# A change to a kernel

A Trainium2 kernel in Tile for eight cores. Each change is traced through the code before it is run; then its result is given, and at the end why.

## The inputs

From the reference program:

~~~python
kernel_name = 'mk_sandwich_d1_jaxref_r8_8b87e7'
~~~

The reference program's inputs, by name, type and shape, before any split over the cores:

~~~text
L0_attn_hidden_states: bfloat16 [2, 512, 512]
L0_attn_Wq_a: bfloat16 [512, 192]
L0_attn_q_a_ln_w: bfloat16 [192]
L0_attn_Wq_b: bfloat16 [192, 6144]
L0_attn_Wkv_a: bfloat16 [512, 128]
L0_attn_kv_a_ln_w: bfloat16 [64]
L0_attn_Wkv_b: bfloat16 [64, 8192]
L0_attn_Wo: bfloat16 [4096, 512]
L0_ffn_w1q: bfloat16 [1376, 128]
L0_ffn_a1: bfloat16 [2, 512]
L0_ffn_b1: bfloat16 [1376, 2]
L0_ffn_w3q: bfloat16 [1376, 128]
L0_ffn_a3: bfloat16 [2, 512]
L0_ffn_b3: bfloat16 [1376, 2]
L0_ffn_w2q: bfloat16 [512, 344]
L0_ffn_a2: bfloat16 [2, 1376]
L0_ffn_b2: bfloat16 [512, 2]
~~~

## The kernel

This version passes the check below.

~~~python
import numpy as np
import ml_dtypes
import concourse.bass as bass
import concourse.tile as tile
from concourse import mybir
from concourse.replica_groups import get_cc_xor_peer_info
F32 = mybir.dt.float32
BF16 = mybir.dt.bfloat16
ALU = mybir.AluOpType
ACTF = mybir.ActivationFunctionType
POOL = mybir.EngineType.Pool
SP = mybir.EngineType.SP
S = 512
D = 512
HPC = 8
QR = 192
CR = 64
def input_shard_spec():
    heads = ("core_b", "hbm")
    return {
        "L0_attn_hidden_states": ("core_a", None, None),
        "L0_attn_Wq_b": (None, heads),
        "L0_attn_Wkv_b": (None, heads),
        "L0_attn_Wo": (heads, None),
    }
def _tables():
    bf = ml_dtypes.bfloat16
    inv = 1.0 / 10000.0 ** (np.arange(0, 64, 2, dtype=np.float32) / 64.0)
    fr = np.outer(np.arange(S, dtype=np.float32), inv).astype(np.float32)
    cos, sin = np.cos(fr), np.sin(fr)
    ident = np.eye(128, dtype=np.float32).astype(bf)
    cn = np.concatenate([cos, cos, -sin, sin], 1).reshape(4, 128, 128).transpose(1, 0, 2).reshape(128, 512).astype(bf)
    ct = np.concatenate([cos.T] * 4, 0)
    st = np.concatenate([-sin.T, sin.T] * 2, 0)
    cb = np.concatenate([ct, st], 1).astype(bf)
    return np.ascontiguousarray(ident), np.ascontiguousarray(cn), np.ascontiguousarray(cb)
def kernel(tc, ins, outs):
    nc = tc.nc
    hid = ins["L0_attn_hidden_states"]
    id_np, cn_np, cb_np = _tables()
    id_d = nc.inline_tensor(id_np, name="const_i")
    cn_d = nc.inline_tensor(cn_np, name="const_n")
    cb_d = nc.inline_tensor(cb_np, name="const_t")
    V, A, P, T = nc.vector, nc.scalar, nc.gpsimd, nc.tensor
    with (
        tc.sbuf_pool(name="c", bufs=1) as cp,
        tc.sbuf_pool(name="w", bufs=2) as wp,
        tc.psum_pool(name="mm", bufs=6) as mmp,
        tc.psum_pool(name="pv", bufs=2) as pvp,
    ):
        zero = cp.tile([128, D], BF16, name="zero")
        V.memset(zero[:], 0.0)
        eps = cp.tile([128, 2], F32, name="eps")
        V.memset(eps[:, 0:1], 1e-5)
        V.memset(eps[:, 1:2], 1e-6)
        def rsqrt(dst, src, which):
            A.activation(out=dst, in_=src, func=ACTF.Ln, bias=eps[:, which:which + 1])
            A.activation(out=dst, in_=dst, func=ACTF.Exp, scale=-0.5)
        def mm(shape, dt=F32):
            return mmp.tile(shape, dt, tag="mm", name="mm")
        def warm(n, rhs=None):
            rhs = zero[:] if rhs is None else rhs
            ps = mm([128, D])
            for i in range(n):
                T.matmul(ps[:], lhsT=zero[:, 0:128], rhs=rhs, start=True, stop=True)
        x = cp.tile([128, 4, D], BF16, name="x")
        hv = hid[:, :, :].rearrange("b (t p) d -> p (b t) d", p=128)
        ident_t = cp.tile([128, 128], BF16, name="ident")
        ident = ident_t[:]
        wqkv = cp.tile([128, 4, 320], BF16, name="wqkv")
        wkv = cp.tile([64, HPC, 256], BF16, name="wkv")
        wqb = cp.tile([96, 2, HPC, 192], BF16, name="wqb")
        cn = cp.tile([128, 4, 128], BF16, name="cn")
        cb = cp.tile([128, 2, S], BF16, name="cb")
        wqbc = cp.tile([128, QR], BF16, name="wqbc")
        wkbc = cp.tile([128, CR], BF16, name="wkbc")
        wo = cp.tile([128, HPC, D], BF16, name="wo")
        xown = cp.tile([128, D], BF16, name="xown")
        w1 = cp.tile([128, 4, 3, 128], BF16, name="w1")
        w3 = cp.tile([128, 4, 3, 128], BF16, name="w3")
        w2 = cp.tile([128, 4, 344], BF16, name="w2")
        b1n = cp.tile([86, 16, 2], BF16, name="b1n")
        b3n = cp.tile([86, 16, 2], BF16, name="b3n")
        a13n = cp.tile([4, D], BF16, name="a13n")
        a2n = cp.tile([2, 1376], BF16, name="a2n")
        b2n = cp.tile([128, 4, 2], BF16, name="b2n")
        wqb_v = ins["L0_attn_Wq_b"][:, :].rearrange("(c p) (h n) -> p c h n", p=96, h=HPC)
        nc.sync.dma_start(out=x[:, 0, :], in_=hv[:, 0, :])
        nc.scalar.dma_start(out=ident, in_=id_d[:, :])
        nc.sync.dma_start(out=wqkv[:, :, 0:192], in_=ins["L0_attn_Wq_a"][:, :].rearrange("(p k) n -> p k n", k=4))
        nc.scalar.dma_start(out=wqkv[:, :, 192:320], in_=ins["L0_attn_Wkv_a"][:, :].rearrange("(p k) n -> p k n", k=4))
        A.preload_act_table_set("natural_log_exp_and_others")
        nc.sync.dma_start(out=wqb[:, 0], in_=wqb_v[:, 0])
        nc.sync.dma_start(out=wqb[:, 1], in_=wqb_v[:, 1])
        P.dma_start(out=wkv[:], in_=ins["L0_attn_Wkv_b"][:, :].rearrange("r (h n) -> r h n", h=HPC))
        P.dma_start(out=cn[:], in_=cn_d[:, :].rearrange("p (t f) -> p t f", t=4))
        P.dma_start(out=wqbc[:], in_=ins["L0_attn_q_a_ln_w"][:].partition_broadcast(128))
        P.dma_start(out=wkbc[:], in_=ins["L0_attn_kv_a_ln_w"][:].partition_broadcast(128))
        for t in range(1, 4):
            nc.sync.dma_start(out=x[:, t, :], in_=hv[:, t, :])
        nc.sync.dma_start(out=cb[:], in_=cb_d[:, :].rearrange("p (a s) -> p a s", a=2))
        P.dma_start(out=b1n[:], in_=ins["L0_ffn_b1"][:, :].rearrange("(p i) r -> p i r", p=86))
        P.dma_start(out=b3n[:], in_=ins["L0_ffn_b3"][:, :].rearrange("(p i) r -> p i r", p=86))
        nc.sync.dma_start(out=wo[:], in_=ins["L0_attn_Wo"][:, :].rearrange("(h p) n -> p h n", p=128))
        nc.sync.dma_start(out=a13n[0:2, :], in_=ins["L0_ffn_a1"][:, :])
        nc.sync.dma_start(out=a13n[2:4, :], in_=ins["L0_ffn_a3"][:, :])
        nc.sync.dma_start(out=a2n[:], in_=ins["L0_ffn_a2"][:, :])
        nc.sync.dma_start(out=b2n[:], in_=ins["L0_ffn_b2"][:, :].rearrange("(p i) r -> p i r", p=128))
        pid = nc.sync.partition_id()
        nc.sync.dma_start(out=xown[:], in_=hid[0, bass.ds((pid % 4) * 128, 128), :])
        for (w, nm) in ((w1, "L0_ffn_w1q"), (w3, "L0_ffn_w3q")):
            V.memset(w[64:128, :, 2, :], 0.0)
            src = ins[nm][:, :].rearrange("(c j) d -> j c d", c=4)
            for j in range(2):
                nc.sync.dma_start(out=w[:, :, j, :], in_=src[j * 128:(j + 1) * 128, :, :])
            nc.sync.dma_start(out=w[0:88, :, 2, :], in_=src[256:344, :, :])
        nc.sync.dma_start(out=w2[:], in_=ins["L0_ffn_w2q"][:, :].rearrange("(t n) j -> n t j", n=128))
        cosT = cb[:, 0, :]
        sinT = cb[:, 1, :]
        wkp = cp.tile([128, 4, 128], BF16, name="wkp")
        pes = wqkv[:, :, 256:320].rearrange("p k (j two) -> p k two j", two=2)
        P.tensor_copy(out=wkp[:, :, 0:64].rearrange("p k (two j) -> p k two j", two=2), in_=pes)
        for q in range(2):
            P.tensor_copy(out=wkp[:, :, 64 + q * 32:96 + q * 32], in_=pes[:, :, 1 - q, :])
        kn = cp.tile([128, 4, 258], BF16, name="kn")
        V.memset(kn[:, :, 128:130], 1.0)
        qnT = cp.tile([96, 2, S], BF16, name="qnT")
        KT = cp.tile([128, 2, S], BF16, name="KT")
        def phase1(t):
            st = wp.tile([128, 6], F32, name="st")
            mv = wp.tile([128, 2], F32, name="mv")
            rs = wp.tile([128, 1], F32, name="rs")
            xn = wp.tile([128, D], BF16, name="xn")
            V.bn_stats(out=st[:], in_=x[:, t, :])
            V.bn_aggr(out=mv[:], in_=st[:])
            rsqrt(rs[:], mv[:, 1:2], 0)
            V.tensor_scalar(out=xn[:], in0=x[:, t, :], scalar1=mv[:, 0:1], scalar2=rs[:], op0=ALU.subtract, op1=ALU.mult)
            xp = mm([128, 4, 128], BF16)
            for k in range(4):
                T.transpose(out=xp[:, k, :], in_=xn[:, k::4], identity=ident)
            xT = wp.tile([128, 4, 128], BF16, name="xT")
            A.copy(out=xT[:], in_=xp[:])
            y = mm([128, 384])
            for k in range(4):
                T.matmul(y[:, 0:256], lhsT=xT[:, k, :], rhs=wqkv[:, k, 0:256], start=(k == 0), stop=False)
            for k in range(4):
                T.matmul(y[:, 256:384], lhsT=xT[:, k, :], rhs=wkp[:, k, :], start=False, stop=(k == 3))
            ss = wp.tile([128, 2], F32, name="ss")
            junk = wp.tile([128, QR], BF16, name="junk")
            A.activation(out=junk[:], in_=y[:, 0:192], func=ACTF.Square, scale=float(192 ** -0.5), accum_out=ss[:, 0:1])
            A.activation(out=junk[:, 0:64], in_=y[:, 192:256], func=ACTF.Square, scale=0.125, accum_out=ss[:, 1:2])
            r2 = wp.tile([128, 2], F32, name="r2")
            rsqrt(r2[:], ss[:], 1)
            t12 = wp.tile([128, 128], F32, name="t12")
            V.tensor_tensor(out=t12[:], in0=y[:, 256:384], in1=cn[:, t, :], op=ALU.mult)
            dup = [128, 2, 64]
            V.tensor_tensor(out=kn[:, t, 130:258].rearrange("p (a j) -> p a j", a=2), in0=t12[:, 0:64].unsqueeze(1).to_broadcast(dup),
                            in1=t12[:, 64:128].unsqueeze(1).to_broadcast(dup), op=ALU.add)
            qn = wp.tile([128, QR], BF16, name="qn")
            V.scalar_tensor_tensor(out=qn[:], in0=y[:, 0:192], scalar=r2[:, 0:1], in1=wqbc[:], op0=ALU.mult, op1=ALU.mult)
            V.scalar_tensor_tensor(out=kn[:, t, 0:128].rearrange("p (a j) -> p a j", a=2), in0=y[:, 192:256].unsqueeze(1).to_broadcast(dup),
                                   scalar=r2[:, 1:2], in1=wkbc[:].unsqueeze(1).to_broadcast(dup), op0=ALU.mult, op1=ALU.mult)
            tp = mm([128, 4, 128], BF16)
            for c in range(2):
                T.transpose(out=tp[0:96, c, :], in_=qn[:, c * 96:(c + 1) * 96], identity=ident)
            for c in range(2):
                T.transpose(out=tp[:, 2 + c, :], in_=kn[:, t, c * 130:c * 130 + 128], identity=ident)
            V.tensor_copy(out=qnT[:, :, t * 128:(t + 1) * 128], in_=tp[0:96, 0:2, :])
            A.copy(out=KT[:, :, t * 128:(t + 1) * 128], in_=tp[:, 2:4, :])
        WAb = cp.tile([96, 2, 4, 128], BF16, name="WAb")
        WP = cp.tile([96, 2, 4, 128], BF16, name="WP")
        WR = cp.tile([96, 2, 4, 128], BF16, name="WR")
        wkT = cp.tile([128, 2, HPC, 64], BF16, name="wkT")
        wqT = cp.tile([128, 2, HPC, 96], BF16, name="wqT")
        wvo = cp.tile([128, 4, D], BF16, name="wvo")
        def prep_rope():
            src = wqb[:, :, :, 128:192].rearrange("p c h (j two) -> p (c h) two j", two=2)
            P.tensor_copy(out=WP[:].rearrange("p c g (a two j) -> p (c g a) two j", a=2, two=2), in_=src)
            dst = WR[:].rearrange("p c g (a two j) -> p (c g a) two j", a=2, two=2)
            for q in range(2):
                P.tensor_copy(out=dst[:, :, q, :], in_=src[:, :, 1 - q, :])
        def prep_abs():
            wt = mm([128, 2, HPC, 64], BF16)
            for q in range(2):
                for h in range(HPC):
                    T.transpose(out=wt[:, q, h, :], in_=wkv[:, h, q * 128:(q + 1) * 128], identity=ident[0:64, 0:64])
            V.tensor_copy(out=wkT[:, 0], in_=wt[:, 0])
            A.copy(out=wkT[:, 1], in_=wt[:, 1])
            for c in range(2):
                wq_ps = mm([128, HPC, 96], BF16)
                for h in range(HPC):
                    T.transpose(out=wq_ps[:, h, :], in_=wqb[:, c, h, 0:128], identity=ident[0:96, 0:96])
                if c == 0:
                    V.tensor_copy(out=wqT[:, c], in_=wq_ps[:])
                else:
                    A.copy(out=wqT[:, c], in_=wq_ps[:])
            for c in range(2):
                wa_ps = mm([96, 512])
                for h in range(HPC):
                    T.matmul(wa_ps[:, h * 64:(h + 1) * 64], lhsT=wqT[:, c, h, :], rhs=wkT[:, 0, h, :], start=True, stop=True)
                if c == 0:
                    V.tensor_copy(out=WAb[:, c].rearrange("p g f -> p (g f)"), in_=wa_ps[:])
                else:
                    A.copy(out=WAb[:, c].rearrange("p g f -> p (g f)"), in_=wa_ps[:])
        def prep_vo():
            for g in range(4):
                wv_ps = mm([128, D])
                for i in range(2):
                    h = 2 * g + i
                    T.matmul(wv_ps[i * 64:(i + 1) * 64, :], lhsT=wkT[:, 1, h, :], rhs=wo[:, h, :], start=True, stop=True)
                if g % 2 == 0:
                    A.copy(out=wvo[:, g, :], in_=wv_ps[:])
                else:
                    V.tensor_copy(out=wvo[:, g, :], in_=wv_ps[:])
        a1p = cp.tile([128, 4, 2, 128], BF16, name="a1p")
        b13T = cp.tile([128, 1416], BF16, name="b13T")
        a2t = cp.tile([128, 4, 3, 2], BF16, name="a2t")
        b2T = cp.tile([128, D], BF16, name="b2T")
        u2 = cp.tile([128, 128], BF16, name="u2")
        b13n = cp.tile([86, 16, 4], BF16, name="b13n")
        P.memset(a1p[:], 0.0)
        P.memset(b13T[:], 0.0)
        P.memset(a2t[:], 0.0)
        P.memset(b2T[:], 0.0)
        P.memset(u2[:], 0.0)
        def prep_lora():
            P.tensor_copy(out=b13n[:, :, 0:2], in_=b1n[:])
            P.tensor_copy(out=b13n[:, :, 2:4], in_=b3n[:])
            lp = mm([128, 4, 4])
            for k in range(4):
                T.matmul(lp[:, k, :], lhsT=a13n[:, k * 128:(k + 1) * 128], rhs=ident[0:4, 0:4], start=True, stop=True)
            V.tensor_copy(out=a1p[:, :, 0, 0:2], in_=lp[:, :, 0:2])
            V.tensor_copy(out=a1p[:, :, 1, 2:4], in_=lp[:, :, 2:4])
            l2 = mm([128, 4, 3, 2])
            for c in range(4):
                for j in range(3):
                    n = 128 if j < 2 else 88
                    h0 = c * 344 + j * 128
                    T.matmul(l2[0:n, c, j, :], lhsT=a2n[:, h0:h0 + n], rhs=ident[0:2, 0:2], start=True, stop=True)
            V.tensor_copy(out=a2t[:, :, 0:2, :], in_=l2[:, :, 0:2, :])
            V.tensor_copy(out=a2t[0:88, :, 2, :], in_=l2[0:88, :, 2, :])
            l3 = mm([2, 128, 4])
            for i in range(4):
                T.matmul(l3[:, :, i], lhsT=b2n[:, i, :], rhs=ident, start=True, stop=True)
            A.copy(out=b2T[0:2, :], in_=l3[:].rearrange("r p i -> r (p i)"))
            for p0 in (0, 32, 64):
                n = min(32, 86 - p0)
                l4 = mm([4, 32, 16])
                for i in range(16):
                    T.matmul(l4[:, 0:n, i], lhsT=b13n[:, i, :], rhs=ident[0:86, p0:p0 + n], start=True, stop=True)
                A.copy(out=b13T[0:4, p0 * 16:(p0 + n) * 16], in_=l4[:, 0:n, :].rearrange("r p i -> r (p i)"))
        QA = cp.tile([128, 4, 4, 128], BF16, name="QA")
        QP = cp.tile([128, 4, 4, 128], BF16, name="QP")
        o = cp.tile([128, 4, HPC, 64], BF16, name="o")
        recs = cp.tile([128, 4, HPC], F32, name="recs")
        send = cp.tile([128, 4, D], BF16, name="send")
        scale = float(192 ** -0.5)
        def qproj(t):
            ts_ = slice(t * 128, (t + 1) * 128)
            res = []
            for W in (WAb, WP, WR):
                ps = mm([128, 4, 128])
                for g in range(4):
                    for c in range(2):
                        T.matmul(ps[:, g, :], lhsT=W[:, c, g, :], rhs=qnT[:, c, ts_], start=(c == 0), stop=(c == 1))
                if W is WAb:
                    A.copy(out=QA[:, t], in_=ps[:])
                else:
                    tt = wp.tile([128, 4, 128], BF16, name="tt", bufs=4)
                    tab = cosT if W is WP else sinT
                    V.tensor_tensor(out=tt[:], in0=ps[:], in1=tab[:, ts_].unsqueeze(1).to_broadcast([128, 4, 128]), op=ALU.mult)
                    res.append(tt)
            V.tensor_tensor(out=QP[:, t], in0=res[0][:], in1=res[1][:], op=ALU.add)
        def attend(t):
            pvs = [pvp.tile([128, 2, 2, 65], F32, tag="pv", name="pv") for _ in range(2)]
            order = [t] + list(range(t))
            for n, kb in enumerate(order):
                ks = slice(kb * 128, (kb + 1) * 128)
                scs = [mm([128, 4, 128]) for _ in range(2)]
                for (m, Q) in ((0, QA), (1, QP)):
                    for e in range(2):
                        r = slice(64 * e, 64 * e + 64)
                        T.matmul(scs[e][:], lhsT=KT[r, m, ks], rhs=Q[r, t].rearrange("p g q -> p (g q)"), start=(m == 0), stop=(m == 1))
                pt = wp.tile([128, 2, 4, 128], BF16, name="pt", bufs=6)
                for e in range(2):
                    A.activation(out=pt[:, e], in_=scs[e][:], func=ACTF.Exp, scale=scale)
                    if kb == t:
                        P.affine_select(out=pt[:, e], in_=pt[:, e], pattern=[[0, 4], [1, 128]], compare_op=ALU.is_ge, fill=0.0, base=0, channel_multiplier=-1)
                for g in range(4):
                    for e in range(2):
                        T.matmul(pvs[g // 2][:, g % 2, e, :], lhsT=pt[:, e, g, :], rhs=kn[:, kb, 64:129],
                                 start=(n == 0 and g % 2 == 0 and e == 0), stop=(n == t and g % 2 == 1 and e == 1))
            oT = wp.tile([128, 4, 128], BF16, name="oT")
            op_ = mm([128, 4, 128], BF16)
            for hf in range(2):
                hs = slice(4 * hf, 4 * hf + 4)
                pv = pvs[hf][:].rearrange("p g e f -> p (g e) f")
                V.reciprocal(out=recs[:, t, hs], in_=pv[:, :, 64])
                V.tensor_tensor(out=o[:, t, hs, :], in0=pv[:, :, 0:64], in1=recs[:, t, hs].unsqueeze(2).to_broadcast([128, 4, 64]), op=ALU.mult)
            for g in range(4):
                T.transpose(out=op_[:, g, :], in_=o[:, t, 2 * g:2 * g + 2, :].rearrange("p a b -> p (a b)"), identity=ident)
            V.tensor_copy(out=oT[:], in_=op_[:])
            ps = mm([128, D])
            for g in range(4):
                T.matmul(ps[:], lhsT=oT[:, g, :], rhs=wvo[:, g, :], start=(g == 0), stop=(g == 3))
            A.copy(out=send[:, t, :], in_=ps[:])
        warm(8)
        phase1(0)
        prep_rope()
        prep_abs()
        phase1(1)
        qproj(0)
        phase1(2)
        phase1(3)
        prep_vo()
        attend(0)
        qproj(1)
        attend(1)
        qproj(2)
        attend(2)
        qproj(3)
        prep_lora()
        attend(3)
        w1T = cp.tile([128, 4, 3, 128], BF16, name="w1T")
        w3T = cp.tile([128, 4, 3, 128], BF16, name="w3T")
        w2T = cp.tile([128, 3, D], BF16, name="w2T")
        V.memset(w2T[64:128, 2, :], 0.0)
        for (wn, wT) in ((w1, w1T), (w3, w3T)):
            for g in range(2):
                tp = mm([128, 6, 128], BF16)
                for j in range(6):
                    T.transpose(out=tp[:, j, :], in_=wn[:, 2 * g + j // 3, j % 3, :], identity=ident)
                (V.tensor_copy if g == 0 else A.copy)(out=wT[:, 2 * g:2 * g + 2].rearrange("p c j f -> p (c j) f"), in_=tp[:])
        for j in range(3):
            n = 128 if j < 2 else 88
            tp = mm([128, 4, 128], BF16)
            for t in range(4):
                T.transpose(out=tp[0:n, t, :], in_=w2[:, t, j * 128:j * 128 + n], identity=ident)
            (A.copy if j == 1 else V.tensor_copy)(out=w2T[0:n, j, :], in_=tp[0:n].rearrange("p t f -> p (t f)"))
        rec = cp.tile([128, 4, D], BF16, name="rec")
        with tc.collective(replica_groups=[list(range(8))], shared_outs=[rec[:]], sems=1) as cc:
            (rsem,) = cc.sems
            for arm in tc.SwitchCoreId([POOL], n=128):
                me = arm.logical % 4
                for xr in range(4):
                    pr_ = get_cc_xor_peer_info(arm.logical, xr)
                    cc.remote_dma(rec[:, me, :], send[:, me ^ xr, :], remote_sem=rsem, pid=pr_.peer_pid,
                                  routing_id=pr_.peer_routing_id, dma_engine_mask=0xFFFF)
            cc.wait_inc(rsem, 64, acquire=[rec[:]])
        def layer_stats(src):
            st_ = wp.tile([128, 6], F32, name="st")
            mv_ = wp.tile([128, 2], F32, name="mv")
            rs_ = wp.tile([128, 1], F32, name="rs")
            V.bn_stats(out=st_[:], in_=src)
            V.bn_aggr(out=mv_[:], in_=st_[:])
            rsqrt(rs_[:], mv_[:, 1:2], 0)
            return mv_, rs_
        asum = mm([128, D])
        for j in range(4):
            T.matmul(asum[:], lhsT=ident, rhs=rec[:, j, :], start=(j == 0), stop=(j == 3))
        warm(8, rec[:, 0, :])
        mv_, rs_ = layer_stats(asum[:])
        x1 = cp.tile([128, D], F32, name="x1")
        V.tensor_scalar(out=x1[:], in0=asum[:], scalar1=mv_[:, 0:1], scalar2=rs_[:], op0=ALU.subtract, op1=ALU.mult)
        V.tensor_tensor(out=x1[:], in0=x1[:], in1=xown[:], op=ALU.add)
        mv_, rs_ = layer_stats(x1[:])
        xn2 = cp.tile([128, D], BF16, name="xn2")
        V.tensor_scalar(out=xn2[:], in0=x1[:], scalar1=mv_[:, 0:1], scalar2=rs_[:], op0=ALU.subtract, op1=ALU.mult)
        xs_ps = mm([128, 128])
        for k in range(4):
            T.matmul(xs_ps[:], lhsT=xn2[:, k * 128:(k + 1) * 128], rhs=ident, start=(k == 0), stop=(k == 3))
        xt_ps = mm([128, 4, 128], BF16)
        for k in range(4):
            T.transpose(out=xt_ps[:, k, :], in_=xn2[:, k * 128:(k + 1) * 128], identity=ident)
        xsT = cp.tile([128, 128], BF16, name="xsT")
        V.tensor_copy(out=xsT[:], in_=xs_ps[:])
        xnT2 = cp.tile([128, 4, 128], BF16, name="xnT2")
        V.tensor_copy(out=xnT2[:], in_=xt_ps[:])
        tl_ps = mm([128, 2, 128])
        for r in range(2):
            for k in range(4):
                T.matmul(tl_ps[:, r, :], lhsT=a1p[:, k, r, :], rhs=xnT2[:, k, :], start=(k == 0), stop=(k == 3))
        tl = cp.tile([128, 2, 128], BF16, name="tl")
        V.tensor_scalar(out=tl[:], in0=tl_ps[:], scalar1=0.5, scalar2=None, op0=ALU.mult)
        gu = cp.tile([128, 4, 3, 128], BF16, name="gu")
        gs = cp.tile([128, 3, 128], BF16, name="gs")
        u_ps = pvp.tile([2, 128], F32, tag="pv", name="pv")
        f_ps = pvp.tile([128, D], F32, tag="pv", name="pv")
        for c in range(4):
            gps = [mm([128, 3, 128]) for _ in range(2)]
            for (r, wT) in ((0, w1T), (1, w3T)):
                for j in range(3):
                    T.matmul(gps[r][:, j, :], lhsT=wT[:, c, j, :], rhs=xsT[:], start=(j == 0), stop=False)
                for j in range(3):
                    h0 = c * 344 + j * 128
                    T.matmul(gps[r][:, j, :], lhsT=b13T[:, h0:h0 + 128], rhs=tl[:, r, :], start=False, stop=(j == 2))
            sg = wp.tile([128, 3, 128], BF16, name="sg")
            A.activation(out=sg[:], in_=gps[0][:], func=ACTF.Silu)
            V.tensor_tensor(out=gu[:, c], in0=gps[1][:], in1=sg[:], op=ALU.mult)
            if c == 1:
                V.tensor_tensor(out=gs[:], in0=gu[:, 0], in1=gu[:, 1], op=ALU.add)
            if c == 2:
                V.tensor_tensor(out=gs[:], in0=gs[:], in1=gu[:, 2], op=ALU.add)
            for j in range(3):
                T.matmul(u_ps[:], lhsT=a2t[:, c, j, :], rhs=gu[:, c, j, :], start=(c == 0 and j == 0), stop=(c == 3 and j == 2))
        A.preload_act_table_set("natural_log_exp_and_others")
        for j in range(3):
            T.matmul(f_ps[:], lhsT=gs[:, j, :], rhs=w2T[:, j, :], start=(j == 0), stop=False)
        for j in range(3):
            T.matmul(f_ps[:], lhsT=gu[:, 3, j, :], rhs=w2T[:, j, :], start=False, stop=False)
        V.tensor_scalar(out=u2[0:2, :], in0=u_ps[:], scalar1=0.5, scalar2=None, op0=ALU.mult)
        T.matmul(f_ps[:], lhsT=u2[:], rhs=b2T[:], start=False, stop=True)
        mv_, rs_ = layer_stats(f_ps[:])
        fin = cp.tile([128, D], BF16, name="fin")
        ft = cp.tile([128, D], F32, name="ft")
        V.tensor_scalar(out=ft[:], in0=f_ps[:], scalar1=mv_[:, 0:1], scalar2=rs_[:], op0=ALU.subtract, op1=ALU.mult)
        V.tensor_tensor(out=fin[:], in0=ft[:], in1=x1[:], op=ALU.add)
        out = outs[0][:, :, :].rearrange("b (r p) d -> p (b r) d", p=128)
        allr = cp.tile([128, 8, D], BF16, name="allr")
        with tc.collective(replica_groups=[list(range(8))], shared_outs=[allr[:]], sems=1, stream="gather") as cc:
            (rsem,) = cc.sems
            for arm in tc.SwitchCoreId([POOL, SP], n=128):
                me = arm.logical % 8
                if me != 0:
                    pr_ = get_cc_xor_peer_info(arm.logical, me)
                    cc.remote_dma(allr[:, me, :], fin[:], remote_sem=rsem, pid=pr_.peer_pid,
                                  routing_id=pr_.peer_routing_id, dma_engine_mask=pr_.peer_dma_mask)
                else:
                    n_in = sum(get_cc_xor_peer_info(arm.logical ^ s_, s_).peer_dma_mask.bit_count() for s_ in range(1, 8))
                    nc.sync.dma_start(out=out[:, 0, :], in_=fin[:])
                    cc.wait_entry_barrier(synchronizes=[allr[:]])
                    cc.wait_inc(rsem, n_in, acquire=[allr[:]])
                    nc.sync.dma_start(out=out[:, 1:8, :], in_=allr[:, 1:8, :])
~~~

## The check

Each version is built for the chip and then run in the instruction-level simulator with its race detector on. The run must end, and the outputs must be finite and agree with the reference within bounds. A version can fail by a data race, a semaphore race, a deadlock, NaN or inf, wrong values, a read of memory that it has not written, or a refusal by the build. The simulator fills memory that was never written with NaN and refuses most reads of bytes that still belong to an earlier tile. Tile gives a tile its slot at its first write; tiles of one tag take their slots in the order in which the code first writes them, while other ready work may be reordered; a deadlock over slots is found when the kernel is built.

## Change 1, to the kernel above

~~~diff
--- before.py
+++ after.py
@@ -18,7 +18,7 @@
 def input_shard_spec():
     heads = ("core_b", "hbm")
     return {
-        "L0_attn_hidden_states": ("core_a", None, None),
+        "L0_attn_hidden_states": ("core_a", heads, None),
         "L0_attn_Wq_b": (None, heads),
         "L0_attn_Wkv_b": (None, heads),
         "L0_attn_Wo": (heads, None),
@@ -29,7 +29,7 @@
     fr = np.outer(np.arange(S, dtype=np.float32), inv).astype(np.float32)
     cos, sin = np.cos(fr), np.sin(fr)
     ident = np.eye(128, dtype=np.float32).astype(bf)
-    cn = np.concatenate([cos, cos, -sin, sin], 1).reshape(4, 128, 128).transpose(1, 0, 2).reshape(128, 512).astype(bf)
+    cn = np.concatenate([cos, cos, -sin, sin], 1).astype(bf)
     ct = np.concatenate([cos.T] * 4, 0)
     st = np.concatenate([-sin.T, sin.T] * 2, 0)
     cb = np.concatenate([ct, st], 1).astype(bf)
@@ -63,19 +63,18 @@
             ps = mm([128, D])
             for i in range(n):
                 T.matmul(ps[:], lhsT=zero[:, 0:128], rhs=rhs, start=True, stop=True)
-        x = cp.tile([128, 4, D], BF16, name="x")
-        hv = hid[:, :, :].rearrange("b (t p) d -> p (b t) d", p=128)
+        x = cp.tile([128, D], BF16, name="x")
         ident_t = cp.tile([128, 128], BF16, name="ident")
         ident = ident_t[:]
         wqkv = cp.tile([128, 4, 320], BF16, name="wqkv")
         wkv = cp.tile([64, HPC, 256], BF16, name="wkv")
-        wqb = cp.tile([96, 2, HPC, 192], BF16, name="wqb")
-        cn = cp.tile([128, 4, 128], BF16, name="cn")
+        wqb0 = cp.tile([128, HPC, 192], BF16, name="wqb0")
+        wqb1 = cp.tile([128, 2, 2, 192], BF16, name="wqb1")
+        cn = cp.tile([128, 128], BF16, name="cn")
         cb = cp.tile([128, 2, S], BF16, name="cb")
         wqbc = cp.tile([128, QR], BF16, name="wqbc")
         wkbc = cp.tile([128, CR], BF16, name="wkbc")
         wo = cp.tile([128, HPC, D], BF16, name="wo")
-        xown = cp.tile([128, D], BF16, name="xown")
         w1 = cp.tile([128, 4, 3, 128], BF16, name="w1")
         w3 = cp.tile([128, 4, 3, 128], BF16, name="w3")
         w2 = cp.tile([128, 4, 344], BF16, name="w2")
@@ -84,30 +83,28 @@
         a13n = cp.tile([4, D], BF16, name="a13n")
         a2n = cp.tile([2, 1376], BF16, name="a2n")
         b2n = cp.tile([128, 4, 2], BF16, name="b2n")
-        wqb_v = ins["L0_attn_Wq_b"][:, :].rearrange("(c p) (h n) -> p c h n", p=96, h=HPC)
-        nc.sync.dma_start(out=x[:, 0, :], in_=hv[:, 0, :])
+        nc.sync.dma_start(out=x[:], in_=hid[0, :, :])
         nc.scalar.dma_start(out=ident, in_=id_d[:, :])
         nc.sync.dma_start(out=wqkv[:, :, 0:192], in_=ins["L0_attn_Wq_a"][:, :].rearrange("(p k) n -> p k n", k=4))
         nc.scalar.dma_start(out=wqkv[:, :, 192:320], in_=ins["L0_attn_Wkv_a"][:, :].rearrange("(p k) n -> p k n", k=4))
         A.preload_act_table_set("natural_log_exp_and_others")
-        nc.sync.dma_start(out=wqb[:, 0], in_=wqb_v[:, 0])
-        nc.sync.dma_start(out=wqb[:, 1], in_=wqb_v[:, 1])
-        P.dma_start(out=wkv[:], in_=ins["L0_attn_Wkv_b"][:, :].rearrange("r (h n) -> r h n", h=HPC))
-        P.dma_start(out=cn[:], in_=cn_d[:, :].rearrange("p (t f) -> p t f", t=4))
         P.dma_start(out=wqbc[:], in_=ins["L0_attn_q_a_ln_w"][:].partition_broadcast(128))
         P.dma_start(out=wkbc[:], in_=ins["L0_attn_kv_a_ln_w"][:].partition_broadcast(128))
-        for t in range(1, 4):
-            nc.sync.dma_start(out=x[:, t, :], in_=hv[:, t, :])
-        nc.sync.dma_start(out=cb[:], in_=cb_d[:, :].rearrange("p (a s) -> p a s", a=2))
+        nc.sync.dma_start(out=wkv[:], in_=ins["L0_attn_Wkv_b"][:, :].rearrange("r (h n) -> r h n", h=HPC))
+        nc.sync.dma_start(out=wqb0[:], in_=ins["L0_attn_Wq_b"][0:128, :].rearrange("p (h n) -> p h n", h=HPC))
+        q1 = ins["L0_attn_Wq_b"][128:192, :].rearrange("p (gg hf a n) -> p hf gg a n", gg=2, hf=2, a=2)
+        for hf in range(2):
+            nc.sync.dma_start(out=wqb1[64 * hf:64 * hf + 64], in_=q1[:, hf])
+        pid = nc.sync.partition_id()
+        nc.sync.dma_start(out=cn[:], in_=cn_d[bass.ds((pid % 4) * 128, 128), :])
         P.dma_start(out=b1n[:], in_=ins["L0_ffn_b1"][:, :].rearrange("(p i) r -> p i r", p=86))
         P.dma_start(out=b3n[:], in_=ins["L0_ffn_b3"][:, :].rearrange("(p i) r -> p i r", p=86))
-        nc.sync.dma_start(out=wo[:], in_=ins["L0_attn_Wo"][:, :].rearrange("(h p) n -> p h n", p=128))
-        nc.sync.dma_start(out=a13n[0:2, :], in_=ins["L0_ffn_a1"][:, :])
-        nc.sync.dma_start(out=a13n[2:4, :], in_=ins["L0_ffn_a3"][:, :])
+        nc.scalar.dma_start(out=a13n[0:2, :], in_=ins["L0_ffn_a1"][:, :])
+        nc.scalar.dma_start(out=a13n[2:4, :], in_=ins["L0_ffn_a3"][:, :])
         nc.sync.dma_start(out=a2n[:], in_=ins["L0_ffn_a2"][:, :])
         nc.sync.dma_start(out=b2n[:], in_=ins["L0_ffn_b2"][:, :].rearrange("(p i) r -> p i r", p=128))
-        pid = nc.sync.partition_id()
-        nc.sync.dma_start(out=xown[:], in_=hid[0, bass.ds((pid % 4) * 128, 128), :])
+        nc.sync.dma_start(out=wo[:], in_=ins["L0_attn_Wo"][:, :].rearrange("(h p) n -> p h n", p=128))
+        nc.sync.dma_start(out=cb[:], in_=cb_d[:, :].rearrange("p (a s) -> p a s", a=2))
         for (w, nm) in ((w1, "L0_ffn_w1q"), (w3, "L0_ffn_w3q")):
             V.memset(w[64:128, :, 2, :], 0.0)
             src = ins[nm][:, :].rearrange("(c j) d -> j c d", c=4)
@@ -122,63 +119,78 @@
         P.tensor_copy(out=wkp[:, :, 0:64].rearrange("p k (two j) -> p k two j", two=2), in_=pes)
         for q in range(2):
             P.tensor_copy(out=wkp[:, :, 64 + q * 32:96 + q * 32], in_=pes[:, :, 1 - q, :])
-        kn = cp.tile([128, 4, 258], BF16, name="kn")
-        V.memset(kn[:, :, 128:130], 1.0)
-        qnT = cp.tile([96, 2, S], BF16, name="qnT")
-        KT = cp.tile([128, 2, S], BF16, name="KT")
-        def phase1(t):
+        GW = 578
+        mine = cp.tile([128, GW], BF16, name="mine")
+        V.memset(mine[:, 576:578], 1.0)
+        G = cp.tile([128, 4, GW], BF16, name="G")
+        def phase1():
             st = wp.tile([128, 6], F32, name="st")
             mv = wp.tile([128, 2], F32, name="mv")
             rs = wp.tile([128, 1], F32, name="rs")
             xn = wp.tile([128, D], BF16, name="xn")
-            V.bn_stats(out=st[:], in_=x[:, t, :])
+            V.bn_stats(out=st[:], in_=x[:])
             V.bn_aggr(out=mv[:], in_=st[:])
             rsqrt(rs[:], mv[:, 1:2], 0)
-            V.tensor_scalar(out=xn[:], in0=x[:, t, :], scalar1=mv[:, 0:1], scalar2=rs[:], op0=ALU.subtract, op1=ALU.mult)
+            V.tensor_scalar(out=xn[:], in0=x[:], scalar1=mv[:, 0:1], scalar2=rs[:], op0=ALU.subtract, op1=ALU.mult)
             xp = mm([128, 4, 128], BF16)
             for k in range(4):
                 T.transpose(out=xp[:, k, :], in_=xn[:, k::4], identity=ident)
             xT = wp.tile([128, 4, 128], BF16, name="xT")
-            A.copy(out=xT[:], in_=xp[:])
+            A.copy(out=xT[:, 0:2], in_=xp[:, 0:2])
+            V.tensor_copy(out=xT[:, 2:4], in_=xp[:, 2:4])
             y = mm([128, 384])
             for k in range(4):
                 T.matmul(y[:, 0:256], lhsT=xT[:, k, :], rhs=wqkv[:, k, 0:256], start=(k == 0), stop=False)
             for k in range(4):
                 T.matmul(y[:, 256:384], lhsT=xT[:, k, :], rhs=wkp[:, k, :], start=False, stop=(k == 3))
+            yield
             ss = wp.tile([128, 2], F32, name="ss")
             junk = wp.tile([128, QR], BF16, name="junk")
             A.activation(out=junk[:], in_=y[:, 0:192], func=ACTF.Square, scale=float(192 ** -0.5), accum_out=ss[:, 0:1])
             A.activation(out=junk[:, 0:64], in_=y[:, 192:256], func=ACTF.Square, scale=0.125, accum_out=ss[:, 1:2])
             r2 = wp.tile([128, 2], F32, name="r2")
             rsqrt(r2[:], ss[:], 1)
+            nat = wp.tile([128, 512], BF16, name="nat")
             t12 = wp.tile([128, 128], F32, name="t12")
-            V.tensor_tensor(out=t12[:], in0=y[:, 256:384], in1=cn[:, t, :], op=ALU.mult)
+            V.tensor_tensor(out=t12[:], in0=y[:, 256:384], in1=cn[:], op=ALU.mult)
             dup = [128, 2, 64]
-            V.tensor_tensor(out=kn[:, t, 130:258].rearrange("p (a j) -> p a j", a=2), in0=t12[:, 0:64].unsqueeze(1).to_broadcast(dup),
-                            in1=t12[:, 64:128].unsqueeze(1).to_broadcast(dup), op=ALU.add)
-            qn = wp.tile([128, QR], BF16, name="qn")
-            V.scalar_tensor_tensor(out=qn[:], in0=y[:, 0:192], scalar=r2[:, 0:1], in1=wqbc[:], op0=ALU.mult, op1=ALU.mult)
-            V.scalar_tensor_tensor(out=kn[:, t, 0:128].rearrange("p (a j) -> p a j", a=2), in0=y[:, 192:256].unsqueeze(1).to_broadcast(dup),
-                                   scalar=r2[:, 1:2], in1=wkbc[:].unsqueeze(1).to_broadcast(dup), op0=ALU.mult, op1=ALU.mult)
+            def two(ap):
+                return ap.rearrange("p (a j) -> p a j", a=2)
+            def bc(ap):
+                return ap.unsqueeze(1).to_broadcast(dup)
+            V.tensor_tensor(out=two(nat[:, 384:512]), in0=bc(t12[:, 0:64]), in1=bc(t12[:, 64:128]), op=ALU.add)
+            V.scalar_tensor_tensor(out=two(nat[:, 256:384]), in0=bc(y[:, 192:256]), scalar=r2[:, 1:2], in1=bc(wkbc[:]), op0=ALU.mult, op1=ALU.mult)
+            V.scalar_tensor_tensor(out=nat[:, 0:128], in0=y[:, 0:128], scalar=r2[:, 0:1], in1=wqbc[:, 0:128], op0=ALU.mult, op1=ALU.mult)
+            V.scalar_tensor_tensor(out=two(nat[:, 128:256]), in0=bc(y[:, 128:192]), scalar=r2[:, 0:1], in1=bc(wqbc[:, 128:192]), op0=ALU.mult, op1=ALU.mult)
+            P.tensor_copy(out=mine[:, 512:576], in_=nat[:, 256:320])
             tp = mm([128, 4, 128], BF16)
-            for c in range(2):
-                T.transpose(out=tp[0:96, c, :], in_=qn[:, c * 96:(c + 1) * 96], identity=ident)
-            for c in range(2):
-                T.transpose(out=tp[:, 2 + c, :], in_=kn[:, t, c * 130:c * 130 + 128], identity=ident)
-            V.tensor_copy(out=qnT[:, :, t * 128:(t + 1) * 128], in_=tp[0:96, 0:2, :])
-            A.copy(out=KT[:, :, t * 128:(t + 1) * 128], in_=tp[:, 2:4, :])
-        WAb = cp.tile([96, 2, 4, 128], BF16, name="WAb")
-        WP = cp.tile([96, 2, 4, 128], BF16, name="WP")
-        WR = cp.tile([96, 2, 4, 128], BF16, name="WR")
+            for c in (3, 2, 0, 1):
+                T.transpose(out=tp[:, c, :], in_=nat[:, c * 128:(c + 1) * 128], identity=ident)
+            A.copy(out=mine[:, 256:512], in_=tp[:, 2:4].rearrange("p a f -> p (a f)"))
+            V.tensor_copy(out=mine[:, 0:256], in_=tp[:, 0:2].rearrange("p a f -> p (a f)"))
+            with tc.collective(replica_groups=[list(range(8))], shared_outs=[G[:]], sems=1, stream="tokens") as cc:
+                (gsem,) = cc.sems
+                for arm in tc.SwitchCoreId([POOL], n=128):
+                    me = arm.logical % 4
+                    for xr in range(4):
+                        pr_ = get_cc_xor_peer_info(arm.logical, xr)
+                        cc.remote_dma(G[:, me, :], mine[:], remote_sem=gsem, pid=pr_.peer_pid,
+                                      routing_id=pr_.peer_routing_id, dma_engine_mask=0xFFFF)
+                cc.wait_inc(gsem, 64, acquire=[G[:]])
+        W0 = [cp.tile([128, 4, 128], BF16, name=f"W0{i}") for i in range(3)]
+        W1 = [cp.tile([128, 2, 128], BF16, name=f"W1{i}") for i in range(3)]
         wkT = cp.tile([128, 2, HPC, 64], BF16, name="wkT")
-        wqT = cp.tile([128, 2, HPC, 96], BF16, name="wqT")
+        wqT0 = cp.tile([128, HPC, 128], BF16, name="wqT0")
+        wqT1 = cp.tile([128, HPC, 64], BF16, name="wqT1")
         wvo = cp.tile([128, 4, D], BF16, name="wvo")
         def prep_rope():
-            src = wqb[:, :, :, 128:192].rearrange("p c h (j two) -> p (c h) two j", two=2)
-            P.tensor_copy(out=WP[:].rearrange("p c g (a two j) -> p (c g a) two j", a=2, two=2), in_=src)
-            dst = WR[:].rearrange("p c g (a two j) -> p (c g a) two j", a=2, two=2)
-            for q in range(2):
-                P.tensor_copy(out=dst[:, :, q, :], in_=src[:, :, 1 - q, :])
+            for (wsrc, dp, dr, pat) in ((wqb0[:, :, 128:192], W0[1], W0[2], "p h (j two) -> p h two j"),
+                                        (wqb1[:, :, :, 128:192].rearrange("p gg a n -> p (gg a) n"), W1[1], W1[2], "p h (j two) -> p h two j")):
+                src = wsrc.rearrange(pat, two=2)
+                P.tensor_copy(out=dp[:].rearrange("p g (a two j) -> p (g a) two j", a=2, two=2), in_=src)
+                dst = dr[:].rearrange("p g (a two j) -> p (g a) two j", a=2, two=2)
+                for q in range(2):
+                    P.tensor_copy(out=dst[:, :, q, :], in_=src[:, :, 1 - q, :])
         def prep_abs():
             wt = mm([128, 2, HPC, 64], BF16)
             for q in range(2):
@@ -186,22 +198,28 @@
                     T.transpose(out=wt[:, q, h, :], in_=wkv[:, h, q * 128:(q + 1) * 128], identity=ident[0:64, 0:64])
             V.tensor_copy(out=wkT[:, 0], in_=wt[:, 0])
             A.copy(out=wkT[:, 1], in_=wt[:, 1])
-            for c in range(2):
-                wq_ps = mm([128, HPC, 96], BF16)
-                for h in range(HPC):
-                    T.transpose(out=wq_ps[:, h, :], in_=wqb[:, c, h, 0:128], identity=ident[0:96, 0:96])
-                if c == 0:
-                    V.tensor_copy(out=wqT[:, c], in_=wq_ps[:])
-                else:
-                    A.copy(out=wqT[:, c], in_=wq_ps[:])
-            for c in range(2):
-                wa_ps = mm([96, 512])
-                for h in range(HPC):
-                    T.matmul(wa_ps[:, h * 64:(h + 1) * 64], lhsT=wqT[:, c, h, :], rhs=wkT[:, 0, h, :], start=True, stop=True)
-                if c == 0:
-                    V.tensor_copy(out=WAb[:, c].rearrange("p g f -> p (g f)"), in_=wa_ps[:])
-                else:
-                    A.copy(out=WAb[:, c].rearrange("p g f -> p (g f)"), in_=wa_ps[:])
+            q0 = mm([128, HPC, 128], BF16)
+            for h in range(HPC):
+                T.transpose(out=q0[:, h, :], in_=wqb0[:, h, 0:128], identity=ident)
+            V.tensor_copy(out=wqT0[:, 0:4], in_=q0[:, 0:4])
+            A.copy(out=wqT0[:, 4:8], in_=q0[:, 4:8])
+            q1_ = mm([128, HPC, 64], BF16)
+            for h in range(HPC):
+                g = h // 2
+                r = slice(64 * (g % 2), 64 * (g % 2) + 64)
+                T.transpose(out=q1_[:, h, :], in_=wqb1[r, g // 2, h % 2, 0:128], identity=ident[r, r])
+            V.tensor_copy(out=wqT1[:], in_=q1_[:])
+            yield
+            a0 = mm([128, HPC, 64])
+            for h in range(HPC):
+                T.matmul(a0[:, h, :], lhsT=wqT0[:, h, :], rhs=wkT[:, 0, h, :], start=True, stop=True)
+            A.copy(out=W0[0][:].rearrange("p g f -> p (g f)"), in_=a0[:].rearrange("p h f -> p (h f)"))
+            a1 = mm([128, 2, 2, 64])
+            for h in range(HPC):
+                g = h // 2
+                r = slice(64 * (g % 2), 64 * (g % 2) + 64)
+                T.matmul(a1[r, g // 2, h % 2, :], lhsT=wqT1[:, h, :], rhs=wkT[:, 0, h, :], start=True, stop=True)
+            V.tensor_copy(out=W1[0][:].rearrange("p g f -> p (g f)"), in_=a1[:].rearrange("p g a f -> p (g a f)"))
         def prep_vo():
             for g in range(4):
                 wv_ps = mm([128, D])
@@ -257,70 +275,102 @@
         scale = float(192 ** -0.5)
         def qproj(t):
             ts_ = slice(t * 128, (t + 1) * 128)
+            pss = [mm([128, 4, 128]) for _ in range(3)]
+            for i in range(3):
+                for g in range(4):
+                    T.matmul(pss[i][:, g, :], lhsT=W0[i][:, g, :], rhs=G[:, t, 0:128], start=(g == 0), stop=False)
+            def second(i, g):
+                r = slice(64 * (g % 2), 64 * (g % 2) + 64)
+                T.matmul(pss[i][:, g, :], lhsT=W1[i][r, g // 2, :], rhs=G[r, t, 128:256], start=False, stop=False if g != last[i] else True)
+            seq = [(0, 0), (1, 1), (0, 2), (1, 3), (0, 1), (1, 0), (0, 3), (1, 2), (2, 0), (2, 1), (2, 2), (2, 3)]
+            last = {i: [g for (j, g) in seq if j == i][-1] for i in range(3)}
+            for (i, g) in seq:
+                second(i, g)
+            A.copy(out=QA[:, t], in_=pss[0][:])
             res = []
-            for W in (WAb, WP, WR):
-                ps = mm([128, 4, 128])
-                for g in range(4):
-                    for c in range(2):
-                        T.matmul(ps[:, g, :], lhsT=W[:, c, g, :], rhs=qnT[:, c, ts_], start=(c == 0), stop=(c == 1))
-                if W is WAb:
-                    A.copy(out=QA[:, t], in_=ps[:])
-                else:
-                    tt = wp.tile([128, 4, 128], BF16, name="tt", bufs=4)
-                    tab = cosT if W is WP else sinT
-                    V.tensor_tensor(out=tt[:], in0=ps[:], in1=tab[:, ts_].unsqueeze(1).to_broadcast([128, 4, 128]), op=ALU.mult)
-                    res.append(tt)
+            for i, tab in ((1, cosT), (2, sinT)):
+                tt = wp.tile([128, 4, 128], BF16, name="tt", bufs=4)
+                V.tensor_tensor(out=tt[:], in0=pss[i][:], in1=tab[:, ts_].unsqueeze(1).to_broadcast([128, 4, 128]), op=ALU.mult)
+                res.append(tt)
             V.tensor_tensor(out=QP[:, t], in0=res[0][:], in1=res[1][:], op=ALU.add)
-        def attend(t):
-            pvs = [pvp.tile([128, 2, 2, 65], F32, tag="pv", name="pv") for _ in range(2)]
-            order = [t] + list(range(t))
-            for n, kb in enumerate(order):
-                ks = slice(kb * 128, (kb + 1) * 128)
-                scs = [mm([128, 4, 128]) for _ in range(2)]
-                for (m, Q) in ((0, QA), (1, QP)):
-                    for e in range(2):
-                        r = slice(64 * e, 64 * e + 64)
-                        T.matmul(scs[e][:], lhsT=KT[r, m, ks], rhs=Q[r, t].rearrange("p g q -> p (g q)"), start=(m == 0), stop=(m == 1))
-                pt = wp.tile([128, 2, 4, 128], BF16, name="pt", bufs=6)
+        def scores(t, kb):
+            scs = [mm([128, 4, 128]) for _ in range(2)]
+            for (m, Q) in ((0, QA), (1, QP)):
                 for e in range(2):
-                    A.activation(out=pt[:, e], in_=scs[e][:], func=ACTF.Exp, scale=scale)
-                    if kb == t:
-                        P.affine_select(out=pt[:, e], in_=pt[:, e], pattern=[[0, 4], [1, 128]], compare_op=ALU.is_ge, fill=0.0, base=0, channel_multiplier=-1)
-                for g in range(4):
-                    for e in range(2):
-                        T.matmul(pvs[g // 2][:, g % 2, e, :], lhsT=pt[:, e, g, :], rhs=kn[:, kb, 64:129],
-                                 start=(n == 0 and g % 2 == 0 and e == 0), stop=(n == t and g % 2 == 1 and e == 1))
+                    r = slice(64 * e, 64 * e + 64)
+                    T.matmul(scs[e][:], lhsT=G[r, kb, 256 + 128 * m:384 + 128 * m], rhs=Q[r, t].rearrange("p g q -> p (g q)"), start=(m == 0), stop=(m == 1))
+            pt = wp.tile([128, 2, 4, 128], BF16, name="pt", bufs=6)
+            for e in range(2):
+                A.activation(out=pt[:, e], in_=scs[e][:], func=ACTF.Exp, scale=scale)
+                if kb == t:
+                    P.affine_select(out=pt[:, e], in_=pt[:, e], pattern=[[0, 4], [1, 128]], compare_op=ALU.is_ge, fill=0.0, base=0, channel_multiplier=-1)
+            return pt
+        def attn_v(t, kb, pt, n):
+            if n == 0:
+                pvs[t] = [pvp.tile([128, 2, 2, 65], F32, tag="pv", name="pv") for _ in range(2)]
+            for g in range(4):
+                for e in range(2):
+                    T.matmul(pvs[t][g // 2][:, g % 2, e, :], lhsT=pt[:, e, g, :], rhs=G[:, kb, 512:577],
+                             start=(n == 0 and g % 2 == 0 and e == 0), stop=(n == t and g % 2 == 1 and e == 1))
+            if n == t:
+                for hf in range(2):
+                    hs = slice(4 * hf, 4 * hf + 4)
+                    pv = pvs[t][hf][:].rearrange("p g e f -> p (g e) f")
+                    V.reciprocal(out=recs[:, t, hs], in_=pv[:, :, 64])
+                    V.tensor_tensor(out=o[:, t, hs, :], in0=pv[:, :, 0:64], in1=recs[:, t, hs].unsqueeze(2).to_broadcast([128, 4, 64]), op=ALU.mult)
+        def o_transpose(t):
             oT = wp.tile([128, 4, 128], BF16, name="oT")
             op_ = mm([128, 4, 128], BF16)
-            for hf in range(2):
-                hs = slice(4 * hf, 4 * hf + 4)
-                pv = pvs[hf][:].rearrange("p g e f -> p (g e) f")
-                V.reciprocal(out=recs[:, t, hs], in_=pv[:, :, 64])
-                V.tensor_tensor(out=o[:, t, hs, :], in0=pv[:, :, 0:64], in1=recs[:, t, hs].unsqueeze(2).to_broadcast([128, 4, 64]), op=ALU.mult)
             for g in range(4):
                 T.transpose(out=op_[:, g, :], in_=o[:, t, 2 * g:2 * g + 2, :].rearrange("p a b -> p (a b)"), identity=ident)
             V.tensor_copy(out=oT[:], in_=op_[:])
+            oTs[t] = oT
+        def out_proj(t):
             ps = mm([128, D])
             for g in range(4):
-                T.matmul(ps[:], lhsT=oT[:, g, :], rhs=wvo[:, g, :], start=(g == 0), stop=(g == 3))
+                T.matmul(ps[:], lhsT=oTs[t][:, g, :], rhs=wvo[:, g, :], start=(g == 0), stop=(g == 3))
             A.copy(out=send[:, t, :], in_=ps[:])
+        pvs, oTs = {}, {}
         warm(8)
-        phase1(0)
+        p1 = phase1()
+        pa = prep_abs()
+        next(p1)
         prep_rope()
-        prep_abs()
-        phase1(1)
-        qproj(0)
-        phase1(2)
-        phase1(3)
+        next(pa)
+        next(p1, None)
+        next(pa, None)
+        prep_lora()
         prep_vo()
-        attend(0)
-        qproj(1)
-        attend(1)
-        qproj(2)
-        attend(2)
+        units = [(t, kb) for t in (3, 2, 1, 0) for kb in [t] + list(range(t))]
         qproj(3)
-        prep_lora()
-        attend(3)
+        pend, trq, opq = [], [], []
+        counts = {t: 0 for t in range(4)}
+        def drain(q, fn, keep):
+            while len(q) > keep:
+                fn(q.pop(0))
+        def pv_step(item):
+            t, kb, pt = item
+            attn_v(t, kb, pt, counts[t])
+            counts[t] += 1
+            if counts[t] == t + 1:
+                trq.append(t)
+        for i, (t, kb) in enumerate(units):
+            pt = scores(t, kb)
+            pend.append((t, kb, pt))
+            if i in (1, 3, 5):
+                qproj({1: 2, 3: 1, 5: 0}[i])
+            while opq:
+                out_proj(opq.pop(0))
+            while trq:
+                o_transpose(trq[0])
+                opq.append(trq.pop(0))
+            drain(pend, pv_step, 1)
+        drain(pend, pv_step, 0)
+        for t in trq:
+            o_transpose(t)
+            opq.append(t)
+        for t in opq:
+            out_proj(t)
         w1T = cp.tile([128, 4, 3, 128], BF16, name="w1T")
         w3T = cp.tile([128, 4, 3, 128], BF16, name="w3T")
         w2T = cp.tile([128, 3, D], BF16, name="w2T")
@@ -362,7 +412,7 @@
         mv_, rs_ = layer_stats(asum[:])
         x1 = cp.tile([128, D], F32, name="x1")
         V.tensor_scalar(out=x1[:], in0=asum[:], scalar1=mv_[:, 0:1], scalar2=rs_[:], op0=ALU.subtract, op1=ALU.mult)
-        V.tensor_tensor(out=x1[:], in0=x1[:], in1=xown[:], op=ALU.add)
+        V.tensor_tensor(out=x1[:], in0=x1[:], in1=x[:], op=ALU.add)
         mv_, rs_ = layer_stats(x1[:])
         xn2 = cp.tile([128, D], BF16, name="xn2")
         V.tensor_scalar(out=xn2[:], in0=x1[:], scalar1=mv_[:, 0:1], scalar2=rs_[:], op0=ALU.subtract, op1=ALU.mult)
~~~

### Trace

1. The diff, in order.
 - Sharding: hidden tokens are also split by `heads`, so `hid` is [1,128,512] per core. `cn` becomes a [512,128] DRAM table.
 - Tiles: `x` is [128,512]. `wqb` becomes `wqb0` [128,8,192] and `wqb1` [128,2,2,192]. `xown` is gone.
 - DMAs: reordered, with a `pid % 4` row slice of `cn_d`.
 - `phase1`: one tile, a generator, `nat`, `mine` [128,578], `G` [128,4,578], and a new collective "tokens" with `gsem`.
 - Weights: `W0[i]`, `W1[i]`, `wqT0`, `wqT1`. PSUM tiles `q0`, `q1_`, `a0`, `a1` use tag "mm".
 - `qproj`: three "mm" tiles, with K=64 second halves at partitions 0 or 64.
 - `attend`: split into `scores`, `attn_v`, `o_transpose`, `out_proj` with queues. The residual reads `x`.

2. Token ownership. `hid[0,:,:]` is 128 rows, matching `x`. The passing code took rows `(pid % 4) * 128` and sent tile `me ^ xr` to a peer with `me = logical % 4`. The new slice agrees if (core_b, hbm) count in that order, and the output's "b (r p)" with `me` already makes core_a the top bit. The code that maps axes to cores is not printed. `cn_d` row block `pid % 4` is the same token tile. No fault is visible here.

3. `wqb1` layout. "(gg hf a n)" gives h = 4gg+2hf+a, so g = h//2 = 2gg+hf. Partition half is g%2, index g//2, and a = h%2. For h=0 that is rows 0:64, [0,0]. For h=3, g=1: rows 64:128, [0,1]. For h=7, g=3: rows 64:128, [1,1]. `prep_abs` reads `wqb1[r, g // 2, h % 2, 0:128]`, which agrees. `prep_rope` merges (gg a) with strides 384 and 192, a legal merge, and writes `W1[1]`, `W1[2]` per half.

4. `phase1` contents. `nat` has 0:128 q low, 128:256 q high twice, 256:384 latent twice, 384:512 rope twice. Transposes c=3,2,0,1 fill all of `tp` before it is read. `mine` gets 0:256, 256:512, 512:576 and ones at 576:578, so all 578 columns are written before `remote_dma`. `scores` reads `G[r, kb, 256 + 128 * m:384 + 128 * m]`, latent then rope. `attn_v` reads 512:577, latent plus a one. Every column has its writer.

5. Semaphore. Four sends, xr=0..3, each with mask 0xFFFF, arrive at each core: 4·16 = 64, and `cc.wait_inc(gsem, 64, acquire=[G[:]])` asks for 64. G is written nowhere else. `gsem` belongs to its own collective. This closes.

6. Pool tags. The "mm" order is warm, xp, y, wt, q0, q1_ (six), then tp, a0, a1. tp, a0 and a1 each need a slot that an earlier tile has freed, and the slots of warm, xp and y can come free for them: warm's matmuls, xp's read and y's read, which is in the second part of `phase1`, ahead of a1 in the code, wait for none of the three. `q0` is 8·128·2 = 2048 bytes, one bank; `a0` is 8·64·4 = 2048. `qproj` needs three and `scores` two, each read without needing later tiles. There is no slot cycle.

7. The unit loop has ten units. i=0: (3,3) is pending. i=1: `qproj(2)`, then `attn_v` on unit 0, allocating both pv tiles. i=4: unit 3 finishes t=3. i=5: `o_transpose(3)` and `qproj(0)`. i=6: `out_proj(3)`. i=7 finishes t=2, i=8 transposes it, i=9 projects it and finishes t=1. The tail finishes t=0, then transposes 1 and 0 and projects both. `oT` holds two at most. Each pv pair is read by the normalisation before the next pair is needed. All four `send` blocks are written.

8. `qproj` accumulation. For each i, g=0 starts and clears the bank; g=1..3 overwrite because their bits are clear; the second halves add. `last` gives g=3, 2, 3 for i=0, 1, 2. `G[r, t, 128:256]` holds the high q features in both partition halves, so each half multiplies the right rows. The arithmetic is right.

9. Is a TensorE write order hidden in the K=64 operands? `second(i, g)` takes partitions 0:64 for even g and 64:128 for odd g, so its row tile alternates. The sequence is (0,0),(1,1),(0,2),(1,3),(0,1),(1,0),(0,3),(1,2),(2,0),(2,1),(2,2),(2,3). Neighbours in the first eight use different banks, pss[0] against pss[1]. In the last four the neighbours all write pss[2]: (2,0) from rows 0:64, (2,1) from rows 64:128, (2,2) from 0:64, (2,3) from 64:128. Each writes all 128 partitions, so all quadrants of one bank, at 128 fp32 columns.

10. Do queue order or disjoint columns save step 9? The Trainium skill's TensorE page says matmuls in different row groups run concurrently, starting about 4 ns apart, even though they start and end in program order. Its PSUM page says different row tiles must not write one bank at the same time, that the columns need not coincide, and that such pairs raise `PSUM_COLLISION` at four or more fp32 columns. Tile gives two TensorE instructions queue order only. No semaphore wait or drain stands between (2,0) and (2,1). The suspicion holds.

11. The same check on `q1_`. `T.transpose(out=q1_[:, h, :], in_=wqb1[r, g // 2, h % 2, 0:128], identity=ident[r, r])` uses rows 0:64 for h=0,1, rows 64:128 for h=2,3, then 0:64 and 64:128 again. The whole tile is 8·64·2 = 1024 bytes, one bank. h=1 and h=2 are adjacent, in different row tiles and in all four quadrants of one bank. This comes earlier than step 9, in the first part of `prep_abs`.

12. Other row or column tiles. `scores` keeps `scs[e]` in separate tiles per row half, so its concurrent pairs use separate banks. `a1[r, ...]` uses full K=128 with column halves; column tiles may share a bank at disjoint partitions. `q0` and `a0` use all 128 rows. These close.

13. Engine pairs on one bank: `xT` and `wqT0` are split over ScalarE and VectorE from a single PSUM tile, which Tile serialises within a tensor. VectorE operands take at most one PSUM tensor (`y`, `pss[i]`). `x1` plus `x[:]` reads the loaded own tile. These close.

14. Weighing: dataflow, counts and slots come out right. The one fault is unordered TensorE writes from different row tiles into a shared bank, first at `q1_` h=1 and h=2, again at `pss[2]`. It is a PSUM bank conflict, present on every schedule that keeps program order. The remaining doubt is whether the simulator's detector models row-tile concurrency. The forecast is a data race.

Verdict before the run: it fails with a data race (chance of passing: 36 in 100).

### Result

The version failed with a data race.

~~~text
concourse.bass_interp.WorkerRaceCondition: Worker process crashed during simulation: 1 (exit code 1), 2 (exit code 1), 3 (exit code 1), 4 (exit code 1), 5 (exit code 1), 6 (exit code 1), 7 (exit code 1), 8 (exit code 1)
Worker 1 raised bass_rust.PsumBankConflict: PSUM bank conflict (core 0): PE WRITE(mm_265) and the earlier PE WRITE(mm_265) both use PSUM bank 2, partitions 0-31, and nothing orders them: the earlier instruction is PE instruction #92 and engine PE is only synchronized with PE instructions through #24. PSUM collision: two Tensor Engine matmuls from different row tiles (stationary operands at SBUF partitions 0 and 64, tiling mode 64x128) write the same PSUM bank quadrant (partitions 0-127 and 0-127) without ordering. The PE array runs different row tiles of one tiling mode concurrently; on trn2 t [cut]
Prior Instruction I-267 :  PE Matmult out=[dt.bfloat16@mm_265_set+64:[[512, 128], [1, 64]]] in=[dt.bfloat16@ident_112_set:[[128, 64], [1, 64]], dt.bfloat16@wqb1_116_set+192:[[768, 64], [1, 128]]] start_tensor_calc=True stop_tensor_calc=True is_transpose=True tile_size=(64, 128) tile_position=(0, 0) ldweights=False  layer=timed_kernel
Current Instruction I-268 :  PE Matmult out=[dt.bfloat16@mm_265_set+128:[[512, 128], [1, 64]]] in=[dt.bfloat16@ident_112_set+8256:[[128, 64], [1, 64]], dt.bfloat16@wqb1_116_set+49152:[[768, 64], [1, 128]]] start_tensor_calc=True stop_tensor_calc=True is_transpose=True tile_size=(64, 128) tile_position=(64, 0) ldweights=False  layer=timed_kernel
Prior Instruction Traceback:
File "kernel.py", line 339, in kernel
next(pa)
File "kernel.py", line 210, in prep_abs
T.transpose(out=q1_[:, h, :], in_=wqb1[r, g // 2, h % 2, 0:128], identity=ident[r, r])
~~~

## Trying a fix

Step 11 found this fault. `mm_265` is `q1_`: I-267 is h=1 from rows 0:64, I-268 is h=2 from rows 64:128, both in PSUM bank 2. Step 9's `pss[2]` repeats it; `pss[0]` and `pss[1]` also mix row tiles, non-adjacently. The message is cut after "on trn2 t".

~~~diff
--- before.py
+++ after.py
@@ -180,7 +180,10 @@
         W0 = [cp.tile([128, 4, 128], BF16, name=f"W0{i}") for i in range(3)]
         W1 = [cp.tile([128, 2, 128], BF16, name=f"W1{i}") for i in range(3)]
+        WZ = [cp.tile([128, 4, 128], BF16, name=f"WZ{i}") for i in range(3)]
+        for wz in WZ:
+            V.memset(wz[:], 0.0)
         wkT = cp.tile([128, 2, HPC, 64], BF16, name="wkT")
         wqT0 = cp.tile([128, HPC, 128], BF16, name="wqT0")
-        wqT1 = cp.tile([128, HPC, 64], BF16, name="wqT1")
+        wqT1 = cp.tile([128, 4, 128], BF16, name="wqT1")
         wvo = cp.tile([128, 4, D], BF16, name="wvo")
         def prep_rope():
@@ -204,9 +207,7 @@
             V.tensor_copy(out=wqT0[:, 0:4], in_=q0[:, 0:4])
             A.copy(out=wqT0[:, 4:8], in_=q0[:, 4:8])
-            q1_ = mm([128, HPC, 64], BF16)
-            for h in range(HPC):
-                g = h // 2
-                r = slice(64 * (g % 2), 64 * (g % 2) + 64)
-                T.transpose(out=q1_[:, h, :], in_=wqb1[r, g // 2, h % 2, 0:128], identity=ident[r, r])
+            q1_ = mm([128, 4, 128], BF16)
+            for j in range(4):
+                T.transpose(out=q1_[:, j, :], in_=wqb1[:, j // 2, j % 2, 0:128], identity=ident)
             V.tensor_copy(out=wqT1[:], in_=q1_[:])
             yield
@@ -219,6 +220,10 @@
                 g = h // 2
                 r = slice(64 * (g % 2), 64 * (g % 2) + 64)
-                T.matmul(a1[r, g // 2, h % 2, :], lhsT=wqT1[:, h, :], rhs=wkT[:, 0, h, :], start=True, stop=True)
+                T.matmul(a1[r, g // 2, h % 2, :], lhsT=wqT1[:, 2 * (g // 2) + h % 2, r], rhs=wkT[:, 0, h, :], start=True, stop=True)
             V.tensor_copy(out=W1[0][:].rearrange("p g f -> p (g f)"), in_=a1[:].rearrange("p g a f -> p (g a f)"))
+            for i in range(3):
+                for hf in range(2):
+                    r = slice(64 * hf, 64 * hf + 64)
+                    V.tensor_copy(out=WZ[i][r, hf::2, :], in_=W1[i][r, :, :])
         def prep_vo():
             for g in range(4):
@@ -281,6 +286,5 @@
                     T.matmul(pss[i][:, g, :], lhsT=W0[i][:, g, :], rhs=G[:, t, 0:128], start=(g == 0), stop=False)
             def second(i, g):
-                r = slice(64 * (g % 2), 64 * (g % 2) + 64)
-                T.matmul(pss[i][:, g, :], lhsT=W1[i][r, g // 2, :], rhs=G[r, t, 128:256], start=False, stop=False if g != last[i] else True)
+                T.matmul(pss[i][:, g, :], lhsT=WZ[i][:, g, :], rhs=G[:, t, 128:256], start=False, stop=False if g != last[i] else True)
             seq = [(0, 0), (1, 1), (0, 2), (1, 3), (0, 1), (1, 0), (0, 3), (1, 2), (2, 0), (2, 1), (2, 2), (2, 3)]
             last = {i: [g for (j, g) in seq if j == i][-1] for i in range(3)}
~~~

Four full-row transposes fill `q1_`, and zero-padded `WZ` makes every `qproj` matmul use all 128 rows, so neither place mixes row tiles in a bank. The zero rows add nothing because both halves of `G` are finite. `WZ` adds 3 KiB per partition, and the PSUM tile count is unchanged. The risks are the new head indexing, the stepped slice `hf::2`, and a later fault in the token exchange or the sharding order. Chance of passing: 82 in 100.

The patched version passed the check.

The pass confirms that the patched kernel has no unordered row-tile writes left and that its values agree; it was not run on a chip. The patch cures both places, though neither hunk was tested alone. It gives up the 64-row halves in `qproj` and in the `q1_` transposes, so no two row tiles can overlap there, and it spends 3 KiB per partition on `WZ`. No other printed place needs mending.

## Why change 1 failed

The rule stands in the message and in the Trainium skill's PSUM page: different row tiles of one tiling mode may not write one bank × quadrant at once, and TensorE queue order does not separate them. Before the change, `wqb` and `qnT` held 96-row halves that both started at partition 0, so one row tile served each bank.

A chip could fail here too: that page reports error 1004, measured for such row-tile matmul writes at four or more fp32 columns. No chip run of these 64-column bf16 transposes is shown.

The trace in hindsight. The forecast was right, and step 11 decided it. Step 9's pairs in `pss[2]` are a fault of the same kind; the first run stopped before them, so no run reported them, and the patched version lacks them because its `qproj` matmuls read all 128 rows. The result settles step 14's doubt whether the detector models row tiles. Step 10 cites a measurement on matmuls; for transposes the message supplies the support. Step 2 rested on an unprinted axis-to-core mapping; the patched version keeps that token slice and passes. Step 9 stops short, and step 14 with it, because it compares only neighbours. In `pss[0]`, (0,2) from rows 0:64 and (0,1) from rows 64:128 also write one bank, with only (1,3) between them and nothing but queue order. `pss[1]` has the like pair, (1,3) and (1,0). The patch removes these too.

To carry over. When a change splits K into 64-row halves at partitions 0 and 64, list the TensorE writes per PSUM bank and check that no two unordered ones of one tiling mode, transposes included, come from different row tiles into the same quadrant.
